# A change to a kernel

A Trainium2 kernel in raw Bass. Each change is traced through the code before it is run; then its result is given, and at the end why.

## The inputs

The reference program's inputs, by name, type and shape:

~~~text
x: float32 [8, 256, 256]
ctx_2048: float32 [8, 77, 512]
mask_BxS2_ik0: int32 [8, 77]
g_xattn: float32 [2]
g_ffn: float32 [2]
L0_xattn_b: float32 [1]
L0_ffn_gate_w: float32 [64, 256]
L0_ffn_gate_bias: float32 [64]
L0_ffn_Wg: float32 [64, 176, 256]
L0_ffn_Wu: float32 [64, 176, 256]
L0_ffn_Wd: float32 [64, 256, 176]
L0_ffn_Sg: float32 [352, 256]
L0_ffn_Su: float32 [352, 256]
L0_ffn_Sd: float32 [256, 352]
L1_xattn_w_qkv: float32 [768, 256]
L1_xattn_w_proj: float32 [256, 256]
L1_xattn_b_proj: float32 [256]
L1_ffn_norm_w: float32 [256]
L1_ffn_w1: float32 [1024, 256]
L1_ffn_w3: float32 [1024, 256]
L1_ffn_w2: float32 [256, 1024]
L1_ffn_gate_w: float32 [8, 256]
L1_ffn_a1: float32 [8, 16, 256]
L1_ffn_b1: float32 [8, 1024, 16]
L1_ffn_a3: float32 [8, 16, 256]
L1_ffn_b3: float32 [8, 1024, 16]
L1_ffn_a2: float32 [8, 16, 1024]
L1_ffn_b2: float32 [8, 256, 16]
~~~

## The kernel

This version passes the check below. Parts that the changes do not touch are left out, as marked.

~~~python
from contextlib import ExitStack
import concourse.bass as bass
from concourse import mybir
F32 = mybir.dt.float32
F32R = mybir.dt.float32r
BF16 = mybir.dt.bfloat16
FP16 = mybir.dt.float16
I32 = mybir.dt.int32
ALU = mybir.AluOpType
ACT = mybir.ActivationFunctionType
AX = mybir.AxisListType.X
P = 128
BATCH, SEQ, D = 8, 256, 256
T = BATCH * SEQ
NT = T // P
TB = SEQ // P
DC = D // P
NKEY = 77
LN_EPS, RMS_EPS = 1e-5, 1e-6
NEG, FAR = -1e30, 3e38
H0, DH0 = 8, 32
HC0 = H0 // DC
H1, DH1 = 16, 16
# ... lines 24 to 32 stand in the diff
NKP = NK1 + NK1 % 2
E0, I0, TOPK = 64, 176, 8
NG, GE, TOPG = 8, 8, 4
NGT = NT * NG
ROUTED_SCALE = 2.5
IC = I0 // 2
GU = 2 * I0
NSH = 2
WSLOT = 8
NBLK = T * TOPK // P + E0
NRUN = NBLK - 1
ROWS = T + P
RW = D + E0
YB = TOPK
F1, E1, R1 = 1024, 8, 16
ER = E1 * R1
FC1 = F1 // P
FH = F1 // 2
HF1 = FH // P
LORA_SCALE = 2.0
RAW = F1
AHEAD = 3
OHS = 4
# ... lines 56 to 58 left out
class Chain:
    def __init__(self, eng, sem):
        self.eng, self.sem, self.base, self.k = eng, sem, 0, 0
    def at(self, base):
# ... lines 63 to 71 left out
def after(eng, sem, count):
    if not (isinstance(count, int) and count <= 0):
        eng.wait_ge(sem, count)
def bass_flamingo(nc, A, out):
    with ExitStack() as ctx:
        def tensors(stack):
            return lambda name, shape, dt=F32: stack.enter_context(nc.sbuf_tensor(name, shape, dt))
        sb = tensors(ctx)
        def sem(name):
            return ctx.enter_context(nc.semaphore(name))
        def dram(name, shape, dt=F32):
            return nc.dram_tensor(name, shape, dt, kind="Internal").ap()
        n1_rows = dram("n1_rows", (ROWS, RW))
        y_rows = dram("y_rows", (NRUN * P, D))
        nE_rows = dram("nE_rows", (BATCH, P, DC * SEQ))
        x = sb("x", [P, NT, D])
        stats = sb("stats", [P, NT, 6])
        mv = sb("mv", [P, NT, 2])
        ve = sb("ve", [P, NT])
        half = sb("half", [P, NT])
        r0 = sb("r0", [P, NT])
        r1 = sb("r1", [P, NT])
        rstd = sb("rstd", [P, NT])
        rr = sb("rr", [P, NT])
        ident = sb("ident", [P, P])
        triE = sb("triE", [P, E1, E1])
# ... lines 98 to 110 stand in the diff
        veD = sb("veD", [P, 2, TB])
        r0D = sb("r0D", [P, 2, TB])
        r1D = sb("r1D", [P, 2, TB])
        rstdD = sb("rstdD", [P, 2, TB])
        done_row = sb("done_row", [1, E0], I32)
        free0 = nc.sbuf_bytes_remaining
        with ExitStack() as region:
            s = tensors(region)
            gw0 = s("gw0", [P, DC, E0])
            zero = s("zero", [P, RW])
            nB = s("nB", [P, NT, D])
            nTB = s("nTB", [P, NT, DC, P])
            gb0 = s("gb0", [P, E0])
            scores = s("scores", [P, NT, E0])
            sfc = s("sfc", [P, NGT, GE])
            t1 = s("t1", [P, NGT, GE])
            t2 = s("t2", [P, NGT, GE])
            m1 = s("m1", [P, NGT])
            m2 = s("m2", [P, NGT])
            cnt = s("cnt", [P, NGT])
            gs = s("gs", [P, NT, NG])
            rank = s("rank", [P, NGT])
# ... lines 133 to 140 left out
            nbI = s("nbI", [P, E0], I32)
# ... lines 142 to 146 left out
            slotI = s("slotI", [P, NT * TOPK], I32)
            blkI = s("blkI", [P, NT * TOPK], I32)
# ... lines 149 to 151 left out
            iotaB = s("iotaB", [P, NBLK], FP16)
            id1 = s("id1", [P, NT])
            padv = s("padv", [P, 1])
            ohP = s("ohP", [P, OHS, TOPK, P], FP16)
            ohB = s("ohB", [P, OHS, TOPK, NBLK], FP16)
            isz = s("isz", [P, NBLK])
            idf = s("idf", [P, NBLK])
            blkno = s("blkno", [P, 2])
            le = s("le", [P, 2, E0])
            eB = s("eB", [P, 2])
            size_b = free0 - nc.sbuf_bytes_remaining
        with ExitStack() as region:
            s = tensors(region)
            wqkv = s("wqkv", [P, DC, 3 * D])
            place = s("place", [P, 4, NPAR, P], F32R)
            klow = s("klow", [P, 1])
            kraw = s("kraw", [P, HP1, NKEY])
            ktmp = s("ktmp", [P, HP1, NKEY])
            nTD = s("nTD", [P, DC, SEQ])
            kqh = s("kqh", [P, 2, DC, SEQ], F32R)
            kql = s("kql", [P, 2, DC, SEQ], F32R)
            kM = s("kM", [P, 2, HP1, NKP], F32R)
            wproj = s("wproj", [P, NG1, D])
            bproj = s("bproj", [P, D])
            qP = s("qP", [P, HP1, 2, SEQ], F32R)
# ... lines 177 to 183 stand in the diff
            attU = s("attU", [P, SEQ])
            attN = s("attN", [P, NG1, SEQ])
            size_d = free0 - nc.sbuf_bytes_remaining
        with ExitStack() as region:
            s = tensors(region)
            nA = s("nA", [P, 2, DC, SEQ])
            pr = s("pr", [P, NT, E1])
            m1E = s("m1E", [P, NT])
            s1E = s("s1E", [P, NT])
            rkE = s("rkE", [P, NT * E1])
            selE = s("selE", [P, 3, NT, E1])
            wE = s("wE", [P, 2, NT])
            rho = s("rho", [P, NT])
            maskS = s("maskS", [P, 4, TB, ER])
            maskT = s("maskT", [P, 2, 4, SEQ])
            nTE = [s(f"nTE_{x}", [P, 2, DC, SEQ], F32R) for x in "hl"]
            with ExitStack() as scratch:
                gtE, eqE = (tensors(scratch)(n, [P, NT * E1, E1]) for n in ("gtE", "eqE"))
            lT = [s(f"lT_{x}", [P, 2, 2, 2, SEQ], F32R) for x in "hl"]
            gtL, eqL = (s(n, [P, 2 * TB * E1, E1]) for n in ("gtL", "eqL"))
            gT = [s(f"gT_{x}", [P, 2, 2, SEQ], F32R) for x in "hl"]
            sl = s("sl", [P, 2, SEQ])
            gg = s("gg", [P, 2, 2, SEQ])
            g2r = s("g2r", [P, SEQ])
            gsum = s("gsum", [P, 2, SEQ])
            gsT = [s(f"gsT_{x}", [P, 2, SEQ], F32R) for x in "hl"]
            um = s("um", [ER, 2, SEQ])
            yE = s("yE", [P, TB, D])
            size_f = free0 - nc.sbuf_bytes_remaining
        sb("region2", [P, max(size_b, size_d, size_f) // 4])
        free1 = nc.sbuf_bytes_remaining
        with ExitStack() as region:
            s = tensors(region)
            kA = s("kA", [P, BATCH * DC, HC0 * NKEY])
            vA = s("vA", [NKEY, BATCH, H0, DH0 + 1])
            maskI = s("maskI", [P, BATCH * NKEY], I32)
            bias0 = s("bias0", [P, BATCH, NKEY])
            bvec = s("bvec", [P, 1])
            sA = s("sA", [P, 2, H0, NKEY])
            mxA = s("mxA", [P, 2, H0])
            pA = s("pA", [P, 2, H0, NKEY])
# ... lines 225 to 230 stand in the diff
            wgu = s("wgu", [P, NSH + WSLOT, DC, GU])
            wdn = s("wdn", [IC, NSH + WSLOT, 2, D])
            xg = s("xg", [P, XS, RW])
            wS = s("wS", [P, XS])
            xT = s("xT", [P, 2, DC, P])
            sg = s("sg", [P, 2, I0])
            us = s("us", [P, 2, I0])
# ... lines 238 to 243 stand in the diff
            with ExitStack() as scratch:
                wraw = tensors(scratch)("wraw", [P, 2, RAW])
            b13_l = s("b13_l", [ER, 2, F1], F32R)
            w13 = [s(f"w13_{x}", [P, 2, DC, F1], F32R) for x in "hl"]
            aw2 = [s(f"aw2_{x}", [P, FC1, ER + D], F32R) for x in "hl"]
            b13 = [s("b13_h", [ER, 2, F1], F32R), b13_l]
            ga13 = s("ga13", [P, DC, E1 + 2 * ER])
            b2T = s("b2T", [ER, D])
            nwP = s("nwP", [P, DC])
            size_e = free1 - nc.sbuf_bytes_remaining
        with ExitStack() as region:
            s = tensors(region)
            s("before_yg", [P, 2 * RAW + 2 * 2 * DC * F1])
            yg = s("yg", [P, 2 * TB, YB, D])
            size_y = free1 - nc.sbuf_bytes_remaining
        sb("region1", [P, max(size_a, size_c, size_e, size_y) // 4])
        ps = ctx.enter_context(nc.psum_tensor("ps", [P, 8, 512], F32))
        ld_k, ld_a, ld_small, ld_b, ld_sh, ld_e = (sem(n) for n in ("ld_k", "ld_a", "ld_small", "ld_b", "ld_sh", "ld_e"))
        ld_x = [sem(f"ld_x{g}") for g in range(XG)]
        ld_d = sem("ld_d")
        dve_own, dve_sub, dve_norms, dve_turn, pool_own, pool_turn = (sem(n) for n in ("dve_own", "dve_sub", "dve_norms", "dve_turn", "pool_own", "pool_turn"))
        const_ready = sem("const_ready")
# ... lines 266 to 294 left out
        d_ck, d_n, d_p, d_ea, d_el = (sem(n) for n in ("d_ck", "d_n", "d_p", "d_ea", "d_el"))
        d_s, d_mx, d_exp, d_pt, d_eva, d_evd, d_pv, d_au, d_rec, d_rx, d_den, d_att, d_pr, d_x = (
            sem(n) for n in ("d_s", "d_mx", "d_exp", "d_pt", "d_eva", "d_evd", "d_pv", "d_au", "d_rec", "d_rx", "d_den", "d_att", "d_pr", "d_x"))
# ... lines 298 to 321 left out
        def blocks(eng, body, extra=1, load=None):
# ... lines 323 to 328 left out
            with eng.Fori(1, NBLK // BLOCKS - 1) as i:
                one_pass(BLOCKS * i, i, BLOCKS)
            one_pass(NBLK - BLOCKS, NBLK // BLOCKS - 1, BLOCKS - (NBLK - NRUN) + extra)
# ... lines 332 to 336 left out
                skip_runtime_bounds_check_because="the tables are clamped to these bounds when they are made")
            return values
        EARLY_B, LATE_B = slice(0, NT - 4), slice(NT - 4, NT)
        EARLY_E, LATE_E = slice(0, NT - 2 * TB), slice(NT - 2 * TB, NT)
        def inside(j):
            return not isinstance(j, int) or 0 <= j < NRUN
        def stores_of(q):
            return (NRUN - q + YS - 1) // YS
        STEPS = TB * H1
        CK = 3
        UNIT_AT = ((1,), (3, 4), (7, 8), (11, 12), *((k,) for k in range(14, 30, 2)))
        FIRST_UNIT_AT = ((10,), (12, 13), (16, 17), (20, 21), *((k,) for k in range(22, 30)))
        U_K, U_Q, U_V, U_ROWS = 1, 2, 3, 4
        RESTS = (U_K, U_Q)
        FIRST_BANKS = (2, 5, 6)
        def head_of(k):
            return ORDER[k // TB]
        def values_at(b, r, rows, chunks):
            return v1[rows, r, chunks, :, 0:4:3, :]
        def unit_bank(b, j):
            n = len(FIRST_BANKS) if isinstance(b, int) and b == 0 else 1
            return FIRST_BANKS[j % n], j - n
# ... lines 359 to 372 stand in the diff
        SECOND_REDUCE_AT, SECOND_SUMS_AT, SECOND_VE_AT, SECOND_RSTD_AT, SECOND_NORM_AT = (0, 1, 2, 3), (4, 4), 5, 8, 9
        PROJ_AT, RES_AT = ((6, 7), (9, 10)), (8, 11)
        E_VE_AT, E_POW_AT, E_RSTD_AT, E_NORM_AT = 12, 14, 18, (19, 20)
        E_TURN_AT, E_COPY_AT, E_LOGITS_AT, E_TAKE_AT = (23, 25), (24, 26), 27, 28
        ZERO_PIECES = 6
        E_SUMS = 1
        SELECT_AT = (1, 3, 4, 5, 6, 7, 9, 10, 12, 13, 14)
        HEAD_HIGH_AT, HEAD_HALF_AT, HEAD_TURN_AT, HEAD_RANKS_AT, HEAD_LOW_AT, HEAD_COPY_AT = 4, 19, 21, 23, 25, 27
        HEAD_BANK = 2
        E_VE, E_POW, E_NORMED, E_LOGITS, E_TAKEN, E_STEPS = 1, 2, (3, 4), 9, 10, 10
        SEL_LESS, SEL_EXP, SEL_DONE, SEL_STEPS = 1, 2, 3, 3
        def e_turned(b, r):
            return E_STEPS * b + (6 if last_batch(b) else 5 + 2 * r)
        def e_copied(b, r):
            return E_STEPS * b + (7 + r if last_batch(b) else 6 + 2 * r)
        LATE_TURN_AT, LATE_LOGITS_AT, LATE_EXP_AT = 1, 2, 5
        LATE_SELECT_AT = {4: (0,), 5: (1, 2, 3), 6: (4, 5, 6), 7: (7, 8, 9, 10)}
        def at_step(b, k):
            b, k = (b - 1, k + STEPS) if k < 0 else (b + 1, k - STEPS) if k >= STEPS else (b, k)
            return None if isinstance(b, int) and not 0 <= b < BATCH else (b, k)
        def group_end(b, k, steps):
            n = at_step(b, k - steps)
# ... lines 395 to 421 left out
        def _(sp):
# ... lines 423 to 460 left out
            with sp.Fori(1, E0 // WSLOT) as i:
                for q in range(WSLOT):
                    done = sp.value_load(done_row[0:1, bass.ds((i - 1) * WSLOT + q, 1)], min_val=NT, max_val=NT + NBLK)
# ... lines 464 to 493 left out
            def load_values(b):
                if b >= 2:
                    sp.wait_ge(d_pv, H1 * (b - 1))
                for e in range(2):
                    sp.dma_start(v1[0:NKEY, b % 2, 0, :, 3 * e, :], A["ctx"][b][:, D:2 * D].rearrange("k (p e d) -> e k p d", p=HP1, e=2)[e]).then_inc(d_cv[b % 2], 16)
# ... lines 499 to 521 left out
            for b in range(BATCH):
# ... lines 523 to 526 left out
                if b == BATCH - 1:
                    sp.wait_ge(d_p, UNITS * BATCH)
# ... lines 529 to 543 left out
            for b in range(BATCH):
# ... lines 545 to 547 left out
                sp.dma_start(out[b * SEQ:(b + 1) * SEQ, :].rearrange("(t p) d -> p t d", p=P), yE[:]).then_inc(o_st, 16)
            sp.wait_ge(o_st, 16 * BATCH)
        @block.gpsimd
        def _(pool):
# ... lines 552 to 566 left out
            own.step(pool.iota(iotaB[:], [[1, NBLK]], base=0, channel_multiplier=0, allow_small_or_imprecise_dtypes=True))
# ... lines 568 to 587 left out
            def s_sum(t, r):
                pool.wait_ge(s_y, t + 1)
                pool.wait_ge(b_n, NT)
                rows = x[:, bass.ds(t, 1), :].rearrange("p t d -> p (t d)")
                pool.tensor_tensor(rows, rows, yC[:, r, :], ALU.add).then_inc(s_add, 1)
# ... lines 593 to 605 left out
            def gather(b):
                need = pool.value_load(exp_row[0:1, b:b + 1], min_val=1, max_val=E0)
# ... lines 608 to 612 left out
                pool.indirect_dma_start(out=xg[:, b % XS, :], out_offset=None, in_=n1_rows,
                                        in_offset=bass.IndirectOffsetOnAxis(ap=idx[:, b:b + 1], axis=0)).then_inc(c_g[b % XS], 16)
# ... lines 615 to 654 left out
            own.at(own.k)
# ... lines 656 to 681 left out
            def context(b, r):
# ... lines 683 to 686 left out
                rows = kM[:, r, :, 0:NKEY]
                pool.tensor_copy(rows, kraw[:]).then_inc(d_ck, 1)
                pool.wait_ge(d_ck, CK * b + 1)
                pool.tensor_tensor(ktmp[:], rows.bitcast(F32), klow[:].unsqueeze(2).broadcast_to([P, HP1, NKEY]), ALU.mult).then_inc(d_ck, 1)
                pool.wait_ge(d_ck, CK * b + 2)
                pool.tensor_tensor(rows, kraw[:], ktmp[:], ALU.subtract).then_inc(d_ck, 1)
            def add_bias(b):
                pool.wait_ge(d_n, TB * b + TB)
                for r in range(TB):
                    rows = x[:, bass.ds(TB * b + r, 1), :].rearrange("p t d -> p (t d)")
                    pool.tensor_tensor(rows, rows, bproj[:], ALU.add).then_inc(d_bias, 1)
# ... lines 698 to 702 left out
            GATHER_STEP = STEPS // (TB * TOPK)
# ... lines 704 to 724 left out
            def pool_batch(b, s, i):
# ... lines 726 to 738 left out
                for n in range(TB * TOPK):
                    at = GATHER_STEP * n
                    if to_come(b + 3):
                        gather_in_turn(b + 3, n, STEPS * b + at)
                    if at in SUM_AFTER and b and to_come(b + 2):
                        sum_rows(b + 2, SUM_AFTER.index(at))
                    if at == (FIRST_VE_AT if b == 0 else VE_AT) and to_come(b + 2):
                        power_d(b + 7, slice(s, s + 1))
                    if at == E_POW_AT and b:
                        e_power(b - 1)
                    if (at + GATHER_STEP) % (TB * HG1) == 0:
                        g = at // (TB * HG1)
# ... lines 751 to 797 left out
        def _(act):
            act.wait_ge(ld_small, 64)
            act.activation(tg[:], gates[:], ACT.Tanh).then_inc(tanh_ready, 1)
            def a_copy_nT(t, r):
                act.wait_ge(a_t, t + 1)
                after(act, a_s, t - 1)
                act.copy(nT[:, r, :, :], ps[:, 0, 0:D].rearrange("p (c n) -> p c n", c=DC)).then_inc(a_nT, 1)
# ... lines 805 to 808 left out
            def a_copy_pT(t):
                act.wait_ge(a_pt, t + 1)
                after(act, a_o, t)
                for c in range(DC):
                    act.copy(pTA[:, c * HC0:(c + 1) * HC0, :],
# ... lines 814 to 826 left out
            def b_copy_nT(t):
                r = t % 2
                act.wait_ge(b_t, t + 1)
                act.copy(nTB[:, t, :, :], ps[:, 3 * r, 0:D].rearrange("p (c n) -> p c n", c=DC)).then_inc(b_nT, 1)
# ... lines 831 to 840 left out
            def s_copy_hT(t):
                act.wait_ge(s_th, t + 1)
                after(act, c_dn, t)
                act.copy(hT[:], ps[0:IC, 4, :].rearrange("p (f c n) -> p f c n", f=2, c=2)).then_inc(s_hT, 1)
            def numbered(n):
                rows = ohP[:, n % OHS, :, :].rearrange("p k n -> p (k n)")
                act.wait_ge(b_oh, 2 * n + 1)
                act.activation(rows, rows, ACT.Copy, scale=id1[:, n:n + 1]).then_inc(b_ohn, 1)
            def s_step(t, r, i, tiles=()):
                first = isinstance(t, int) and t == 0
                for f in range(2):
# ... lines 852 to 854 left out
                    act.copy(us[:, f, :], ps[:, 2 + f, I0:GU]).then_inc(s_u, 1)
# ... lines 856 to 877 left out
            def c_copy_xT(b, n):
# ... lines 879 to 882 left out
                act.copy(xT[:, n % 2, :, :], ps[:, n % 2, 0:D].rearrange("p (c n) -> p c n", c=DC)).then_inc(c_xT, 1)
# ... lines 884 to 909 left out
            def d_unit(b, r, j):
                act.wait_ge(d_p, UNITS * b + j + 1)
                bank, _ = unit_bank(b, j)
                two = ps[:, bank, :].rearrange("p (c n) -> p c n", c=DC)
                if j < U_K:
                    i = act.copy(nTD[:], two)
                elif j == U_K:
                    i = act.copy(kqh[:, 0, :, :], two)
                elif j == U_V:
                    for e in range(2):
                        i = act.copy(v1[:, r, 1:3, :, 3 * e, :], ps[:, bank, :].rearrange("p (t h e d) -> p t h e d", t=TB, h=HP1, e=2)[:, :, :, e, :])
                elif j == U_Q:
                    i = act.activation(kqh[:, 1, :, :], two, ACT.Copy, scale=float(DH1) ** -0.5)
                else:
                    m, p = rows_of(j)
                    if m:
                        for h in range(2):
                            rows = slice(h * (P // 2), (h + 1) * (P // 2))
                            i = act.copy(qP[rows, p:p + 2, h, :], ps[rows, bank, :].rearrange("p (c n) -> p c n", c=DC))
                    else:
                        i = act.copy(kM[:, r, p:p + 2, NKEY:NK1], two)
                i.then_inc(d_ea, 1)
            def d_softmax(b, k):
                act.wait_ge(d_mx, STEPS * b + k + 1)
                after(act, d_pt, STEPS * b + last_in_bank(k) + 1)
                act.activation(pD[:, k % AHEAD, :], ps[:, score_bank(k), 0:NK1], ACT.Exp, bias=nmx[:, k:k + 1],
                               accum_out=den[:, k // TB // HG1, head_of(k) % HG1, k % TB:k % TB + 1]).then_inc(d_exp, 1)
# ... lines 937 to 944 stand in the diff
                act.copy(attU[:], ps[:, 4, 0:SEQ]).then_inc(d_au, 1)
            def f_high_nT(b, r, i):
                act.wait_ge(f_ld[r], 16 * (i + 1))
                after(act, f_h, FC1 * (b - 1))
                act.copy(nTE[0][:, r, :, :], nA[:, r, :, :]).then_inc(f_nT, 1)
            def f_copy_masks(b, r):
                act.wait_ge(f_low, LOW_STEPS * b + LOW_TURNED)
                after(act, f_out, OUT_STEPS * (b - 1))
                act.copy(maskT[:, r, 0:2, :], ps[:, 6, :].rearrange("p (k n) -> p k n", k=2))
                act.copy(maskT[:, r, 2:4, :], ps[:, 7, :].rearrange("p (k n) -> p k n", k=2)).then_inc(f_low, 1)
            def f_high_lT(b, r):
                act.wait_ge(f_low, LOW_STEPS * b + LOW_CHOSEN)
                after(act, f_d, FC1 * (b - 1))
                act.copy(lT[0][:, r, :, :, :], lF).then_inc(f_low, 1)
            def f_copy_half():
                act.wait_ge(f_half, 1)
                act.wait_ge(d_ck, CK * BATCH)
                act.copy(maskT[:, 0, 0:2, :], ps[:, HEAD_BANK, :].rearrange("p (k n) -> p k n", k=2)).then_inc(f_half, 1)
            def f_copy_rest():
                act.wait_ge(f_low, LOW_TURNED)
                act.copy(maskT[:, 0, 2:4, :], ps[:, HEAD_BANK, :].rearrange("p (k n) -> p k n", k=2)).then_inc(f_low, 1)
            def e_exp(tiles, phase):
                act.wait_ge(e_sel, SEL_STEPS * phase + SEL_LESS)
                act.activation(pr[:, tiles, :], pr[:, tiles, :], ACT.Exp).then_inc(e_sel, 1)
            def f_head(k):
                if k == SELECT_AT[0]:
                    e_exp(EARLY_E, 0)
                if k == HEAD_HIGH_AT:
                    act.wait_ge(d_p, UNITS * BATCH)
# ... lines 974 to 995 left out
            for j in range(UNITS):
# ... lines 997 to 1001 left out
            def f_silu(b, f, second):
# ... lines 1003 to 1005 left out
                act.activation(sl[:, int(second), :], ps[:, f % 4, 0:SEQ], ACT.Silu).then_inc(f_s2 if second else f_s1, 1)
            def f_high_g(b, f):
# ... lines 1008 to 1011 left out
                act.copy(gT[0][:, f % 2, :, :], gg[:, f % 2, :, :]).then_inc(f_gh, 1)
                act.wait_ge(f_gs, n + 1)
                act.copy(gsT[0][:, f % 2, :], gsum[:, f % 2, :]).then_inc(f_gsh, 1)
# ... lines 1015 to 1032 left out
        def _(pe):
            def mm(o, lhsT, rhs, start, stop, **kw):
                return pe.matmul(o, lhsT, rhs, start=start, stop=stop, **kw)
# ... lines 1036 to 1041 left out
            def keep_busy(bank, n):
                for _ in range(n):
                    mm(ps[:, bank, 0:2 * P], ident[:], two_idents, True, True)
# ... lines 1045 to 1048 left out
            def a_scores(t, r, b):
                pe.wait_ge(a_nT, t + 1)
                after(pe, a_sub, t - 1)
                for c in range(DC):
                    last = mm(ps[:, 1 + 2 * r + c, 0:HC0 * NKEY], nT[:, r, c, :], kA[:, bass.ds(DC * b + c, 1), :], True, True)
                last.then_inc(a_s, 1)
            def a_step(t, r, i):
# ... lines 1056 to 1068 left out
                for h in range(H0):
                    if h % HC0 == 0:
                        pe.wait_ge(a_pT, 2 * t + h // HC0 + 1)
                    last = mm(ps[:, 7, h * n:(h + 1) * n], pTA[:, h, :], vA[:, bass.ds(i, 1), h, :], True, True)
# ... lines 1073 to 1092 left out
            for t in range(NT):
# ... lines 1094 to 1097 left out
                for c in range(DC):
                    last = mm(ps[:, 1 + t % 2, 0:E0], nTB[:, t, c, :], gw0[:, c, :], c == 0, c == DC - 1)
# ... lines 1100 to 1106 left out
            def transpose_rows(slot, bank, at=0):
                for c in range(DC):
                    last = pe.transpose(ps[:, bank, at + c * P:at + (c + 1) * P], xg[:, slot, c * P:(c + 1) * P], ident[:])
                return last
            def transpose_h(slot, bank, at=0):
                for c in range(2):
                    last = pe.transpose(ps[0:IC, bank, at + c * P:at + (c + 1) * P], hC[:, slot, c * IC:(c + 1) * IC], ident[:])
                return last
            def s_down(t, r):
                after(pe, s_y, t)
                pe.wait_ge(s_hT, t + 1)
                for f in range(2):
                    for c in range(2):
                        last = mm(ps[:, 6, 0:D], hT[:, f, c, :], wdn[:, f, c, :], f == 0 and c == 0, f == 1 and c == 1)
# ... lines 1121 to 1127 left out
            def s_step(t, r, i):
                first = isinstance(t, int) and t == 0
                for f in range(2):
                    after(pe, s_silu, 2 * t + f - 1)
                    after(pe, s_u, 2 * t + f - 1)
                    for c in range(DC):
                        last = mm(ps[:, 2 + f, 0:GU], nTB[:, t, c, :], wgu[:, f, c, :], c == 0, c == DC - 1)
# ... lines 1135 to 1141 left out
            def counts(half):
                for t in range(half * HT, (half + 1) * HT):
                    last = mm(ps[:, 7, 0:E0], onesb[:], selb[:, t, :], t == 0, t == NT - 1, skip_group_check=True)
                return last
            def of_tiles_ahead(half):
                for t in range(HT - 1):
                    rest = HT - 1 - t
                    last = mm(ps[:, POS[half], (t + 1) * E0:HT * E0], onesb[:],
                              selb[:, half * HT + t, :].unsqueeze(1).broadcast_to([P, rest, E0]), False, t == HT - 2, skip_group_check=True)
                return last
            def places_early():
                pe.wait_ge(b_sel, 1)
                mm(ps[:, POS[0], :], triu[:], selb[:, 0:HT, :], True, False, skip_group_check=True)
                of_tiles_ahead(0)
                for t in range(HT):
                    mm(ps[:, POS[1], :], onesb[:], selb[:, t, :].unsqueeze(1).broadcast_to([P, HT, E0]), t == 0, False, skip_group_check=True)
                counts(0)
            def places():
                pe.wait_ge(b_sel, 2)
                counts(1)
                mm(ps[:, POS[1], :], triu[:], selb[:, HT:NT, :], False, False, skip_group_check=True)
                of_tiles_ahead(1).then_inc(b_pos, 1)
            def block_rows():
                pe.wait_ge(b_eb, 1)
                for g in range(2):
                    n = min(P, NBLK - g * P)
                    last = mm(ps[0:1, 7, P * (g + 1):P * (g + 1) + n], eB[:, g:g + 1], ident[:, 0:n], True, True)
                last.then_inc(b_pos, 1)
            def onehots(t, r):
                pe.wait_ge(b_oh, 2 * t + 2)
                pe.wait_ge(b_ohn, t + 1)
                for k in range(TOPK):
                    last = mm(ps[:, POS[1], 0:NBLK], ohP[:, r, k, :], ohB[:, r, k, :], t == 0 and k == 0, t == NT - 1 and k == TOPK - 1)
# ... lines 1175 to 1192 left out
            def load_slot(j):
                if j < NRUN:
                    slots[j] = pe.value_load(slot_row[0:1, j:j + 1], min_val=NSH, max_val=NSH + WSLOT - 1)
# ... lines 1196 to 1201 left out
            def c_up(j):
# ... lines 1203 to 1206 left out
                for c in range(DC):
                    last = mm(ps[:, 2 + n % 2, 0:GU], xT[:, n % 2, c, :], wgu[:, bass.ds(slot, 1), c, :], c == 0, c == DC - 1)
                last.then_inc(c_gu, 1)
            def c_step(j):
# ... lines 1211 to 1216 left out
                if j > 0:
# ... lines 1218 to 1221 left out
                    for c in range(2):
                        last = mm(ps[:, 6 + s2, 0:D], hT[:, s2, c, :], wdn[:, bass.ds(slot, 1), c, :], c == 0, c == 1)
# ... lines 1224 to 1247 left out
            def d_unit(b, j, parts=(0, 1)):
                bank, last_unit = unit_bank(b, j)
                after(pe, d_ea, UNITS * b + last_unit + 1)
                if last_unit in RESTS:
                    pe.wait_ge(d_el, len(RESTS) * b + RESTS.index(last_unit) + 1)
                if unit_needs(j) > last_unit:
                    pe.wait_ge(d_ea, UNITS * b + unit_needs(j) + 1)
# ... lines 1255 to 1257 left out
                        for c in range(DC):
                            last = pe.transpose(ps[:, bank, (c * TB + r) * P:(c * TB + r + 1) * P], nS[:, r, c * P:(c + 1) * P], ident[:])
                elif j in (U_K, U_Q):
                    at = D if j == U_K else 0
                    for g in parts:
                        for c in range(DC):
                            last = mm(ps[:, bank, g * SEQ:(g + 1) * SEQ], wqkv[:, c, at + g * P:at + (g + 1) * P], nTD[:, c, :], c == 0, c == DC - 1)
                elif j == U_V:
                    for r in parts:
                        for c in range(DC):
                            last = mm(ps[:, bank, r * D:(r + 1) * D], nTD[:, c, r * P:(r + 1) * P], wqkv[:, c, 2 * D:3 * D], c == 0, c == DC - 1)
                else:
                    m, p0 = rows_of(j)
                    if isinstance(b, int) and b == 0:
                        pe.wait_ge(r_done, 2)
                        pe.wait_ge(d_el, 1 + m)
                    for e in range(2):
                        p = p0 + e
                        o = ps[:, bank, e * SEQ:(e + 1) * SEQ]
                        mm(o, place[:, 2 - 2 * m, p % NPAR, :], kqh[:, m, p // NPAR, :], True, False)
                        last = mm(o, place[:, 3 - 2 * m, p % NPAR, :], kql[:, m, p // NPAR, :], False, True)
                if 1 in parts:
# ... lines 1280 to 1287 stand in the diff
                mm(ps[:, score_bank(k), 0:NKP], qP[:, h // 2, h % 2, t * P:(t + 1) * P], kM[:, s, h // 2, :], True, True).then_inc(d_s, 1)
            KEYS_AT = (0, NKEY, NKEY + P)
            def d_transpose(b, k):
                pe.wait_ge(d_exp, STEPS * b + k + 1)
                after(pe, d_eva if k % 2 else d_evd, H1 * b + k // 2)
                for c, at in enumerate(KEYS_AT):
                    last = pe.transpose(ps[:, 5 + k % 2, c * P:(c + 1) * P], pD[:, k % AHEAD, at:at + P], ident[:])
                last.then_inc(d_pt, 1)
            def d_values(b, h0, s, i):
                g = h0 // HG1
                if h0 == 0:
                    pe.wait_ge(d_cv[s], 32 * (i + 1))
                pe.wait_ge(d_eva, H1 * b + h0 + HPV)
                pe.wait_ge(d_evd, H1 * b + h0 + HPV)
                if h0 % HG1 == 0:
                    after(pe, d_au, NG1 * b + g)
                for c, rows in enumerate((NKEY, P, P)):
# ... lines 1305 to 1311 stand in the diff
            def d_sums(b, g):
                pe.wait_ge(d_rx, NG1 * b + g + 1)
                after(pe, d_att, NG1 * b + g)
                if g == E_SUMS and not (isinstance(b, int) and b == 0):
                    pe.wait_ge(e_in, E_STEPS * b)
                after(pe, d_x, TB * b)
                for t in range(TB):
                    last = pe.transpose(ps[:, 3, t * P:(t + 1) * P], recX[:, t, :, :].rearrange("p h n -> p (h n)"), ident[:])
                last.then_inc(d_den, 1)
            def d_project(b, t, part):
                if part == 0:
                    pe.wait_ge(d_att, NG1 * (b + 1))
                    after(pe, d_x, TB * b + t)
                for g in range(part * NG1 // 2, (part + 1) * NG1 // 2):
                    last = mm(ps[:, 3, D:2 * D], attN[:, g, t * P:(t + 1) * P], wproj[:, g, :], g == 0, g == NG1 - 1)
                if part:
                    last.then_inc(d_pr, 1)
            def e_turn(b, r):
                pe.wait_ge(e_in, E_STEPS * b + E_NORMED[1] if r == 0 else e_copied(b, 0))
                pe.wait_ge(d_x, TB * (b + 1))
                pe.wait_ge(d_att, NG1 * (b + 1) + E_SUMS)
                for c in range(DC):
                    last = pe.transpose(ps[:, 3, D + c * P:D + (c + 1) * P], nS[:, r, c * P:(c + 1) * P], ident[:])
                last.then_inc(e_in, 1)
            def e_logits(b, bank, at):
                pe.wait_ge(ld_e, 16 * 5)
                pe.wait_ge(e_in, e_copied(b, TB - 1))
                for r in range(TB):
                    for c in range(DC):
                        last = mm(ps[:, bank, at + r * E1:at + (r + 1) * E1], nTs[:, c, r * P:(r + 1) * P], ga13[:, c, 0:E1], c == 0, c == DC - 1)
                last.then_inc(e_in, 1)
            def head_masks(kind):
                for j in range(2):
                    for t in range(TB):
                        at = j * SEQ + t * P
                        last = pe.transpose(ps[:, HEAD_BANK, at:at + P], maskS[:, kind + j, t, :], ident[:])
                return last
            def f_head(k):
                if k == HEAD_HALF_AT:
                    pe.wait_ge(d_ea, UNITS * BATCH)
# ... lines 1352 to 1359 left out
            def f_ranks(b, r, bank):
                pe.wait_ge(f_low, LOW_STEPS * b + LOW_COPIED)
                for m in range(2):
                    for c in range(DC):
                        last = mm(ps[:, bank, m * SEQ:(m + 1) * SEQ], ga13[:, c, E1 + m * ER:E1 + (m + 1) * ER],
                                  nA[:, r, c, :], c == 0, c == DC - 1)
                last.then_inc(f_low, 1)
            def split_products(o, stationary, moving, start, stop, **kw):
                for n, (a, b) in enumerate(((0, 0), (0, 1), (1, 0))):
                    last = mm(o, stationary[a], moving[b], start and n == 0, stop and n == 2, **kw)
                return last
            def f_base(b, r, f, m):
                for c in range(DC):
                    split_products(ps[:, f % 4, m * SEQ:(m + 1) * SEQ], [w[:, m, c, f * P:(f + 1) * P] for w in w13],
                                   [n[:, r, c, :] for n in nTE], m == 0 and c == 0, False, skip_group_check=True)
            def d_batch(b, s, i):
                for k in range(STEPS):
# ... lines 1377 to 1380 left out
                    if n and (n[1] + 1) % (TB * HPV) == 0:
                        d_values(n[0], n[1] // TB + 1 - HPV, s if k >= VALUES_AFTER else 1 - s, i)
                    if n := group_end(b, k, DEN_AT):
                        d_sums(*n)
                    for t in range(TB):
                        if k in PROJ_AT[t] and not (isinstance(b, int) and b == 0):
                            d_project(b - 1, t, PROJ_AT[t].index(k))
                    for j, steps in enumerate(unit_at(b)):
                        if k in steps and not last_batch(b):
                            d_unit(b + 1, j, (steps.index(k),) if len(steps) > 1 else (0, 1))
                    if not (isinstance(b, int) and b == 0):
                        if k in E_TURN_AT:
                            e_turn(b - 1, E_TURN_AT.index(k))
# ... lines 1394 to 1398 left out
            for j in range(UNITS):
# ... lines 1400 to 1403 left out
            d_values(BATCH - 1, H1 - HPV, 1, 0)
# ... lines 1405 to 1410 left out
            pe.wait_ge(d_exp, TB * H1 * BATCH)
# ... lines 1412 to 1420 left out
            pe.wait_ge(d_eva, H1 * BATCH)
            pe.wait_ge(d_evd, H1 * BATCH)
# ... lines 1423 to 1429 left out
            def f_masks(b):
# ... lines 1431 to 1433 left out
                for kind in range(4):
                    for t in range(TB):
                        at = (kind % 2) * SEQ + t * P
                        last = pe.transpose(ps[:, 6 + kind // 2, at:at + P], maskS[:, kind, t, :], ident[:])
                last.then_inc(f_low, 1)
            def f_low_rank(r, f, m, which):
                return split_products(ps[:, f % 4, m * SEQ:(m + 1) * SEQ], [w[:, m, f * P:(f + 1) * P] for w in b13],
# ... lines 1441 to 1475 left out
            def f_low_out(b):
                pe.wait_ge(f_out, OUT_STEPS * b + OUT_ADDED)
                for t in range(TB):
                    last = mm(ps[:, 4, t * D:(t + 1) * D], um[:, 0, t * P:(t + 1) * P], b2T[:], False, True, skip_group_check=True)
# ... lines 1480 to 1504 left out
        def _(dve):
            own, sub, norms = Chain(dve, dve_own), Chain(dve, dve_sub), Chain(dve, dve_norms)
            total = [0]
            def begin():
                own.at(total[0])
            def end():
                total[0] += own.k
                own.at(total[0])
            def per_tile(t, n):
                own.at(total[0] + n * t)
# ... lines 1515 to 1569 left out
            def a_less_max(t, r, b):
                dve.wait_ge(a_s, t + 1)
                after(dve, a_exp, t - 1)
                sub.at(2 * t)
# ... lines 1574 to 1579 left out
            def a_step(t, r, i):
# ... lines 1581 to 1585 left out
                own.at(total[0] if first else total[0] + 3 * t - 1)
# ... lines 1587 to 1716 left out
            blk_slot = slot_row[:]
            own.link(dve.tensor_scalar(blk_slot, ps[0:1, 7, P:P + NBLK], float(E0 - 1), None, ALU.min))
            own.step(dve.tensor_scalar(exp_row[:], blk_slot, 1.0, None, ALU.add))
# ... lines 1720 to 1736 left out
            def onehots(t, r):
                after(dve, b_ohu, t - OHS + 1)
                rows_of_a_tile(ohP[:, r, :, :], iotaP, parH, t, P).then_inc(b_oh, 1)
                rows_of_a_tile(ohB[:, r, :, :], iotaB, blkH, t, NBLK).then_inc(b_oh, 1)
# ... lines 1741 to 1747 left out
            own.link(dve.tensor_scalar(isz[:], ps[:, 5, 0:NBLK], 0.0, None, ALU.is_equal))
            own.link(dve.scalar_tensor_tensor(out=idf[:], in0=isz[:], scalar=padv[:, 0:1], in1=ps[:, 5, 0:NBLK], op0=ALU.mult, op1=ALU.add))
            dve.tensor_scalar(idx[:], idf[:], -1.0, None, ALU.add).then_inc(b_idx, 1)
# ... lines 1751 to 1765 left out
            def clear(n):
                if n < 2:
                    dve.memset(v1[:, n, :, :, :, :], 0.0).then_inc(d_zero, 1)
# ... lines 1769 to 1772 left out
            def load_experts(j):
                regs["expert"] = table(dve, exp_row, j, BLOCKS, 1, E0)
# ... lines 1775 to 1785 left out
            def e_norm(b, r):
                dve.wait_ge(d_p, min(UNITS * (b + 2) + 1, UNITS * BATCH))
                after(dve, e_in, E_STEPS * b)
                norm(TB * b + r, r, rr).then_inc(e_in, 1)
            def e_copy(b, r, bank, at):
# ... lines 1791 to 1793 left out
                dve.tensor_tensor(nTs[:, :, r * P:(r + 1) * P], ps[:, bank, at:at + D].rearrange("p (c n) -> p c n", c=DC),
                                  nwP[:].unsqueeze(2).broadcast_to([P, DC, P]), ALU.mult).then_inc(e_in, 1)
            def e_take(b, bank, at):
                dve.wait_ge(e_in, E_STEPS * b + E_LOGITS)
                dve.tensor_copy(lg[:, TB * b:TB * (b + 1), :], ps[:, bank, at:at + TB * E1].rearrange("p (t e) -> p t e", t=TB)).then_inc(e_in, 1)
# ... lines 1799 to 1855 left out
            def d_sum(b, s, r):
                t = TB * b + r
                sub.at(sum_step(b) + r)
# ... lines 1859 to 1863 left out
            def d_ve(b, s):
                sub.at(sum_step(b) + TB)
                sub.wait()
                for r in range(TB):
                    sub.step(dve.bn_aggr(mvD[:, s, r, :], stD[:, s, r, :]))
                sub.wait()
                dve.tensor_scalar(veD[:, s, :], mvD[:, s, :, 1], LN_EPS, None, ALU.add).then_inc(ve_ready, 1)
            def d_rstd(b, s):
                sub.at(sum_step(b) + 2 * TB)
                newton(pow_ready, b + 5, r0D[:, s, :], r1D[:, s, :], veD[:, s, :], rstdD[:, s, :], 1.0, sub)
            def d_norm(b, s):
                for r in range(TB):
                    after(dve, d_p, UNITS * (b - 1) + 1)
                    after(dve, e_in, E_STEPS * (b - 2))
                    dve.tensor_scalar(nS[:, r, None, :], x[:, bass.ds(TB * b + r, 1), :], mvD[:, s, r, 0:1],
                                      rstdD[:, s, r:r + 1], ALU.subtract, ALU.mult).then_inc(d_n, 1)
            def d_rest(b, j):
                dve.wait_ge(d_ea, UNITS * b + j + 1)
                m = int(j == U_Q)
                dve.scalar_tensor_tensor(out=kql[:, m, :, :], in0=ps[:, unit_bank(b, j)[0], :].rearrange("p (c n) -> p c n", c=DC),
                                         scalar=float(DH1) ** -0.5 if m else 1.0, in1=kqh[:, m, :, :].bitcast(F32),
                                         op0=ALU.mult, op1=ALU.subtract).then_inc(d_el, 1)
            def d_max(b, k):
                dve.wait_ge(d_s, STEPS * b + k + 1)
                dve.tensor_reduce(nmx[:, k:k + 1], ps[:, score_bank(k), 0:NK1], AX, ALU.max, negate=True).then_inc(d_mx, 1)
# ... lines 1889 to 1896 stand in the diff
                dve.reciprocal(rec[:, g, :, :], den[:, g, :, :]).then_inc(d_rec, 1)
            def d_att_out(b, g):
                dve.wait_ge(d_au, NG1 * b + g + 1)
                dve.wait_ge(d_den, NG1 * b + g + 1)
                after(dve, d_pr, TB * b)
                dve.tensor_tensor(attN[:, g, :], attU[:], ps[:, 3, 0:SEQ], ALU.mult).then_inc(d_att, 1)
            def d_residual(b, r):
                t = TB * b + r
                own.at(total[0] + t)
                dve.wait_ge(d_pr, t + 1)
                dve.wait_ge(d_bias, t + 1)
                dve.scalar_tensor_tensor(out=x[:, bass.ds(t, 1), :], in0=ps[:, 3, None, D:2 * D], scalar=tg[:, 1:2],
                                         in1=x[:, bass.ds(t, 1), :], op0=ALU.mult, op1=ALU.add).then_inc(d_x, 1)
                dve.wait_ge(d_x, t + 1)
                own.step(tile_stats(t))
            def second_batch(k):
                if k in SECOND_REDUCE_AT:
                    d_reduce(1, 1, *divmod(SECOND_REDUCE_AT.index(k), 2))
                for r in range(TB):
                    if k == SECOND_SUMS_AT[r]:
                        d_sum(1, 1, r)
                if k == SECOND_VE_AT:
                    d_ve(1, 1)
# ... lines 1920 to 1933 left out
            def f_low_in(b, r, bank):
                dve.wait_ge(f_low, LOW_STEPS * b + LOW_RANKS)
                both = ps[:, bank, :].rearrange("p (m n) -> p m n", m=2)
                for which, kind in enumerate((0, 2)):
                    last = dve.tensor_tensor(lF[:, which, :, :], both, maskT[:, r, kind, None, :].broadcast_to([P, 2, SEQ]), ALU.mult)
                last.then_inc(f_low, 1)
            def d_batch(b, r, i):
                for k in range(STEPS):
# ... lines 1942 to 1953 left out
                    if to_come(b + 2):
                        reduce_at, sums_at, ve_at = (FIRST_REDUCE_AT, FIRST_SUMS_AT, FIRST_VE_AT) if b == 0 else (REDUCE_AT, SUMS_AT, VE_AT)
                        if k in reduce_at and b == 0:
                            d_reduce(b + 2, r, *divmod(reduce_at.index(k), 2))
                        if k in sums_at:
                            d_sum(b + 2, r, sums_at.index(k))
# ... lines 1960 to 1968 left out
                    if last_batch(b):
                        if k == SELECT_AT[0]:
                            dve.wait_ge(d_p, UNITS * BATCH)
                            dve.wait_ge(d_s, STEPS * (BATCH - 1))
                        if k in SELECT_AT:
                            select(EARLY_E, 0, gtE, eqE, SELECT_AT.index(k))
# ... lines 1975 to 1982 left out
            dve.memset(ps[:, 4, 0:SEQ], 0.0).then_inc(d_zero, 1)
            dve.wait_ge(s_add, NT)
            def first_halves():
                begin()
                for h, arrived, rows in ((0, k_half, ysum[:, 1, :]), (1, k_ld[1], yg[:, 1, 0, :])):
                    dve.wait_ge(arrived, 16 * HALF_ROWS)
                    own.link(dve.tensor_reduce(rows, yg[:, 1, h * HALF_ROWS:(h + 1) * HALF_ROWS, :].rearrange("p k d -> p d k"), AX, ALU.add))
# ... lines 1990 to 2015 left out
            def f_gated(b, f, second):
# ... lines 2017 to 2020 left out
                dve.tensor_tensor(gg[:, f % 2, int(second), :], sl[:, int(second), :], ps[:, f % 4, SEQ:2 * SEQ], ALU.mult).then_inc(f_g2 if second else f_g1, 1)
# ... lines 2022 to 2075 left out
def kernel(**inputs):
# ... lines 2077 to 2136 left out
    return r.results[0]["out"].reshape(BATCH, SEQ, D)
~~~

## The check

Each version is built for the chip and then run in the instruction-level simulator with its race detector on. The run must end, and the outputs must be finite and agree with the reference within bounds. A version can fail by a data race, a semaphore race, a deadlock, NaN or inf, wrong values, a read of memory that it has not written, or a refusal by the build. The simulator fills memory that was never written with NaN and refuses most reads of bytes that still belong to an earlier tile.

## Change 1, to the kernel above

~~~diff
--- before.py
+++ after.py
@@ -24,9 +24,11 @@
 HP1 = H1 // 2
 NPAR = P // (2 * DH1)
 HG1 = 8
-HPV = 2
+HPV = 4
 HQ = P // 32
-ORDER = [4 * g + h for g in range(H1 // 4) for h in (0, 2, 1, 3)]
+ORDER = [8 * g + 2 * q + e for g in range(H1 // 8) for e in range(2) for q in range(HQ)]
+PT_SLOTS = 5
+PT_SLOT = (0, 1, 2, 3, 4, 0, 2, 3, 1, 0, 3, 4, 2, 1, 3, 4)
 NG1 = H1 // HG1
 UNITS = 4 + HP1
 NK1 = NKEY + SEQ
@@ -98,13 +100,9 @@
         gates = sb("gates", [P, 4])
         tg = sb("tg", [P, 4])
         nS = sb("nS", [P, 2, D])
-        nT = sb("nT", [P, 2, DC, P])
         nTs = sb("nTs", [P, DC, SEQ])
         lg = sb("lg", [P, NT, E1])
-        idx = sb("idx", [P, NBLK], I32)
-        slot_row = sb("slot_row", [1, NBLK], I32)
         slotG = sb("slotG", [P, NT * TOPK], I32)
-        exp_row = sb("exp_row", [1, NBLK], I32)
         ysum = sb("ysum", [P, 2 * TB, D])
         stD = sb("stD", [P, 2, TB, 6])
         mvD = sb("mvD", [P, 2, TB, 2])
@@ -177,7 +175,7 @@
             v1 = s("v1", [P, 2, 3, HP1, 4, DH1])
             nmx = s("nmx", [P, TB * H1])
             pD = s("pD", [P, AHEAD, NK1])
-            pT = s("pT", [P, 2 * HPV, 3, SEQ])
+            pT = s("pT", [P, PT_SLOTS, 3, SEQ])
             den = s("den", [P, NG1, HG1, TB])
             rec = s("rec", [P, NG1, HG1, TB])
             recX = s("recX", [P, TB, HG1, P // HG1])
@@ -225,6 +223,7 @@
             pTA = s("pTA", [NKEY, H0, P])
             recA = s("recA", [P, H0])
             oA = s("oA", [P, H0, DH0])
+            nT = s("nT", [P, 2, DC, P])
             size_a = free1 - nc.sbuf_bytes_remaining
         with ExitStack() as region:
             s = tensors(region)
@@ -238,6 +237,9 @@
             hC = s("hC", [P, 2, I0])
             hT = s("hT", [IC, 2, 2, P])
             yC = s("yC", [P, 4, D])
+            idx = s("idx", [P, NBLK], I32)
+            slot_row = s("slot_row", [1, NBLK], I32)
+            exp_row = s("exp_row", [1, NBLK], I32)
             size_c = free1 - nc.sbuf_bytes_remaining
         with ExitStack() as region:
             s = tensors(region)
@@ -359,14 +361,18 @@
         def unit_needs(j):
             return -1 if j < U_K else U_K - 1 if j < U_ROWS else U_Q if rows_of(j)[0] else U_K
         VALUES_AFTER = 2
+        ROWS_NEEDED_AT = (0, 4, 16, 20)
         SCORE_BANKS = (0, 1, 7)
+        def pT_before(n):
+            same = [m for m in range(n) if PT_SLOT[m] == PT_SLOT[n]]
+            return same[-1] if same else max(m for m in range(H1) if PT_SLOT[m] == PT_SLOT[n]) - H1
         def score_bank(k):
             return SCORE_BANKS[k % AHEAD]
         def last_in_bank(k):
             return k - AHEAD if k >= AHEAD else max(n for n in range(STEPS) if n % AHEAD == k) - STEPS
         def rows_of(j):
             is_q = 1 - (j - U_ROWS) % 2
-            return 1 - is_q if j >= UNITS - 2 else is_q, 2 * ((j - U_ROWS) // 2)
+            return 1 - is_q if j >= UNITS - 4 else is_q, 2 * ((j - U_ROWS) // 2)
         REC_AT, COPY_AT, DEN_AT, ATT_AT = 0, 3, 5, 6
         REDUCE_AT, SUMS_AT, VE_AT, RSTD_AT = (9, 11, 14, 16), (13, 15), 20, 28
         FIRST_REDUCE_AT, FIRST_SUMS_AT, FIRST_VE_AT = (11, 13, 16, 18), (15, 20), 22
@@ -937,8 +943,8 @@
             def d_copy_pT(b, k):
                 h, t = k // TB, k % TB
                 act.wait_ge(d_pt, STEPS * b + k + 1)
-                after(act, d_pv, H1 * b + h - 2 * HPV + 1)
-                act.copy(pT[:, h % (2 * HPV), :, t * P:(t + 1) * P], ps[:, 5 + k % 2, 0:3 * P].rearrange("p (c n) -> p c n", c=3)).then_inc(d_eva, 1)
+                after(act, d_pv, H1 * b + pT_before(h) + 1)
+                act.copy(pT[:, PT_SLOT[h], :, t * P:(t + 1) * P], ps[:, 5 + k % 2, 0:3 * P].rearrange("p (c n) -> p c n", c=3)).then_inc(d_eva, 1)
             def d_copy_group(b, g):
                 act.wait_ge(d_pv, H1 * b + HG1 * (g + 1))
                 after(act, d_att, NG1 * b + g)
@@ -1280,8 +1286,8 @@
                     last.then_inc(d_p, 1)
             def d_scores(b, k, s):
                 h, t = head_of(k), k % TB
-                if k % (TB * 4) == 0:
-                    pe.wait_ge(d_ea, UNITS * b + U_ROWS + 2 * (k // (TB * 4)) + 2)
+                if k in ROWS_NEEDED_AT:
+                    pe.wait_ge(d_ea, UNITS * b + U_ROWS + 2 * ROWS_NEEDED_AT.index(k) + 2)
                 if k == 0:
                     pe.wait_ge(d_ck, CK * (b + 1))
                 after(pe, d_exp, STEPS * b + last_in_bank(k) + 1)
@@ -1305,7 +1311,7 @@
                     for n in range(h0, h0 + HPV):
                         h = ORDER[n]
                         at = 32 * (h // 2 % HQ)
-                        last = mm(ps[at:at + 32, 4, 0:SEQ], v1[0:rows, s, c, h // 2, 2 * (h % 2):2 * (h % 2) + 2, :].rearrange("p a d -> p (a d)"), pT[0:rows, n % (2 * HPV), c, :],
+                        last = mm(ps[at:at + 32, 4, 0:SEQ], v1[0:rows, s, c, h // 2, 2 * (h % 2):2 * (h % 2) + 2, :].rearrange("p a d -> p (a d)"), pT[0:rows, PT_SLOT[n], c, :],
                                   c == 0 and h % 2 == 0, c == 2 and h % 2 == 1, skip_group_check=True)
                         if c == 2:
                             last.then_inc(d_pv, 1)
@@ -1889,8 +1895,8 @@
             def d_copy_pT(b, k):
                 h, t = k // TB, k % TB
                 dve.wait_ge(d_pt, STEPS * b + k + 1)
-                after(dve, d_pv, H1 * b + h - 2 * HPV + 1)
-                dve.tensor_copy(pT[:, h % (2 * HPV), :, t * P:(t + 1) * P], ps[:, 5 + k % 2, 0:3 * P].rearrange("p (c n) -> p c n", c=3)).then_inc(d_evd, 1)
+                after(dve, d_pv, H1 * b + pT_before(h) + 1)
+                dve.tensor_copy(pT[:, PT_SLOT[h], :, t * P:(t + 1) * P], ps[:, 5 + k % 2, 0:3 * P].rearrange("p (c n) -> p c n", c=3)).then_inc(d_evd, 1)
             def d_rec_group(b, g):
                 dve.wait_ge(d_exp, STEPS * b + TB * HG1 * (g + 1))
                 after(dve, d_rx, NG1 * (b - 1) + g + 1)
~~~

### Trace

1. Hunks in order.
 - Constants: `HPV` 2→4, a new `ORDER`, `PT_SLOTS = 5`, and the table `PT_SLOT`.
 - Persistent SBUF: `nT`, `idx`, `slot_row`, `exp_row` leave it.
 - Region D: `pT` goes from 4 to 5 slots.
 - Region A gains `nT` at its end. Region C gains `idx`, `slot_row`, `exp_row` at its end.
 - Helpers: `ROWS_NEEDED_AT`, `pT_before`, and `rows_of` swaps q and k for `j >= UNITS - 4`.
 - ACT `d_copy_pT`: slot and `d_pv` wait.
 - PE `d_scores`: `d_ea` waits. PE `d_values`: slot.
 - DVE `d_copy_pT`: the same as on ACT.

2. `ORDER` is [0,2,4,6,1,3,5,7,8,10,12,14,9,11,13,15]. The first eight are still heads 0–7, so `den[:, k // TB // HG1, head_of(k) % HG1, ...]` and `d_copy_group` keep their groups.

3. PSUM bank 4 in `d_values`. For `h0 = 0` the heads 0,2,4,6 go to partitions 0, 32, 64, 96, each starting at `c == 0 and h % 2 == 0`. Could one start clear another's partial sum? The Trainium skill states that `first_mm` clears only the bank in the written 32-partition quadrants, so four quadrants are independent. For `h0 = 4`, heads 1,3,5,7 accumulate with no start onto the same quadrants, using the zero-padded `v1` half. At `h0 = 8`, `after(pe, d_au, NG1 * b + g)` holds the new starts until bank 4 was copied. Closed.

4. `pT` slots by group: heads 0–3 use 0,1,2,3; 4–7 use 4,0,2,3; 8–11 use 1,0,3,4; 12–15 use 2,1,3,4. No repeat within a group, so four heads are held together.

5. Overwrites of `pT`. `pT_before` gives: n=5→0, 6→2, 7→3, 8→1, 9→5, 10→7, 11→4, 12→6, 13→8, 14→10, 15→11. Across batches: n=0→9−16=−7, 1→−3, 2→−4, 3→−2, 4→−1. Each is the latest earlier user. The wait is `d_pv >= 16*b + m + 1`; `d_pv` rises in n order at `c == 2`, the last read of that slot. Matmuls complete in program order by the skill's TensorE page, so the count proves head m's reads ended. For b=1, n=0 the wait is 10: head 9 of batch 0. Correct.

6. Can these waits deadlock? Values are called when `(n[1] + 1) % (TB * HPV) == 0`. The line defining n is left out, but `VALUES_AFTER = 2` selects the batch parity, consistent with a lag of two: groups fall at steps 9, 17, 25 and 1 of the next batch. Group 0–3 needs copies through step 7. Head 4 (steps 8,9) waits only on the previous batch. Head 5's copy, step 10, needs the group issued at step 9. `d_transpose(12)` is the first transpose that needs copy 10, and it comes later on PE. The same holds for heads 9 (step 18 after 17), 13 (26 after 25) and 1 of the next batch (2 after 1). `d_copy_group(b, 0)` at step 18 wants `d_pv` 8, supplied by step 17. After the loop, `d_values(BATCH - 1, H1 - HPV, 1, 0)` now covers heads 12–15; step 25 covered 8–11. No cycle in the printed lines.

7. Rows needed by scores. Pairs per n are 0,1,2,3,0,1,2,3,4,5,6,7,4,5,6,7. Pair 2 first appears at k=4, pair 4 at k=16, pair 6 at k=20. The waits at 0,4,16,20 ask for `UNITS*b` plus 6, 8, 10, 12, i.e. units through 5, 7, 9, 11. Each unit pair holds q and k of two head pairs in either order, so the counts suffice.

8. `qP` has one copy; are q units early? New q units: j=4 (pairs 0,1), 6 (2,3), 9 (4,5), 11 (6,7).
 - Last reading steps are 11, 15, 27, 31.
 - `UNIT_AT` puts the units at 14, 18, 24, 28; `FIRST_UNIT_AT` at 22, 24, 27, 29.
 - The tight ones are 24 against 27 and 28 against 31, both exactly `AHEAD = 3`.
 - The `d_scores` call is in lines left out; three rotating score banks imply scores issued three steps ahead. The old schedule had the same distance for pairs 6,7 (q unit at 28, reads through 31).
 - With the scores ahead of the unit on PE, the unit's `d_p` follows them by in-order completion, and ACT's `act.wait_ge(d_p, UNITS * b + j + 1)` closes it.
 - `kM` alternates by batch, so k units at 22 and 26 do not touch the slot being read.

9. Operand readiness after the swap. At b=0, j=8 is k: `pe.wait_ge(d_el, 1 + m)` waits 1; j=9 waits 2. For later b, `d_unit` 2 and 3 have already waited for both rests. `unit_needs` follows `rows_of`. Fine.

10. `nT` in region A. Bytes before it: 19712+8448+2464+2464+4+4928+64+4928+4096+32+1024 = 48164, ending at 50212, apart from padding. In region C, `wgu` takes 28160 and `wdn` ends at 48640, so `nT` overlaps the last `wdn` slot and the first `xg` slots. `xg` is filled by a gather indexed by `idx`, which depends on the routing of all tiles, hence on every `a_scores`. The last `wdn` slot already overlapped `pTA` and `oA`, whose final use comes after `a_scores(15)`; the waits on its loads are left out, but any wait that covers `oA` covers `nT`. Printed uses of `nT` are only in phase A.

11. `idx`, `slot_row`, `exp_row` in region C. They start at 61056 + 1284·XS, XS being on a line left out, above region A's end, so writing them late in routing hits no A buffer. Could region Y or E overwrite them while read? `yg` covers 40960–73728, but filling it needs rows of `y_rows` from all blocks, whose work follows the reads of these tables. `b13_h` at 65536 lies inside `yg`'s range and is later still. `ga13` starts at 73728; the three tables end at 63360 + 1284·XS, below it for XS up to 8. That bound is unprinted, as are the load waits. Writers come before readers: `blk_slot`, `exp_row[:]` and `idx[:]` on DVE, then `b_idx`.

12. Space: persistent drops 2048 + 3·768 = 4352 B. `pT` grows 3072 B, at most that much in region2. Region1 is set by `size_e` (about 76872 B) unless XS exceeds 10, so the total does not grow.

13. Region2 aliasing: `pT` starts near 86752 and what follows moves by 3072. Region F ends near 71 KB, so phase F overlaps none of the shifted buffers; earlier D buffers do not move.

14. No fault was found. The riskiest new access is ACT's write of `qP` for pairs 4,5 by unit 9 at step 24, closed by the `d_p` wait behind scores three steps ahead. Next is the region C placement of `exp_row`, closed through the dependence of `yg` on all blocks. The forecast is a pass, with residual doubt over a data race in lines left out.

Verdict before the run: it passes the check (chance of passing: 83 in 100).

### Result

The version passed the check. It also gave the right result on a Trainium2 chip.

## Why change 1 passed

A near version failed with a data race:

~~~text
RaceCondition: Single-core race (core 0)
WRITE(qP) without proper synchronization with prior op READ(qP) which is PE instruction #2740, but this WRITE is only synchronized with PE instructions through #2739.
Prior Instruction I-18664 :  PE Matmult wait:S[d_exp]>=R[PE_tmp_18661] out=[dt.float32@ps_set+3584:[[4096, 128], [1, 334]]] in=[dt.float32r@kM_set+4342:[[5344, 128], [1, 334]], dt.float32r@qP_set+2816:[[4096, 128], [1, 128]]] start_tensor_calc=True stop_tensor_calc=True tile_size=(128, 128) tile_position=(0, 0)  update:S[d_s]++1
[cut]
~~~

From that version to this one:

~~~diff
--- before.py
+++ after.py
@@ -373,5 +373,5 @@
         def rows_of(j):
             is_q = 1 - (j - U_ROWS) % 2
-            return 1 - is_q if j >= UNITS - 2 else is_q, 2 * ((j - U_ROWS) // 2)
+            return 1 - is_q if j >= UNITS - 4 else is_q, 2 * ((j - U_ROWS) // 2)
         REC_AT, COPY_AT, DEN_AT, ATT_AT = 0, 3, 5, 6
         REDUCE_AT, SUMS_AT, VE_AT, RSTD_AT = (9, 11, 14, 16), (13, 15), 20, 28
~~~

The riskiest access is ACT's `act.copy(qP[rows, p:p + 2, h, :], ...)` for the next batch, because `qP` has one copy. The new `ORDER` gives pairs 4 and 5 to n = 8, 9, 12, 13, so their last scores are k = 24 to 27; in the old order they were 20 to 23.

With `UNITS - 2`, unit j = 8 is the query unit for pairs 4 and 5, and `UNIT_AT` places it at step 22. With `UNITS - 4`, units 8 and 9 swap: keys at step 22, queries at 24.

The message fits the near version. Offset 2816 = 5·512 + 256 is pair 5, second head, t = 0; the `kM` offset 4342 = 13·334 is slot 1, pair 5; ps+3584 is bank 7. That is k = 26. PE order protects only reads before the unit's matmuls, and the write was ordered only through #2739, one instruction short of #2740. The unnamed writer is likely unit 8's ACT copy.

With scores three steps ahead, step 22 has issued through k = 25 and step 24 through 27. The old kernel's unit 8 at step 22 was safe because its last read was k = 23. The rule, from code and message: the write must be ordered behind the last score reading that pair, for instance by a `d_p` wait from a unit behind that score.

The trace in hindsight. The forecast was right. Step 8 decided it: it found `qP` single, listed the last reading steps 11, 15, 27 and 31, and set unit 9 at step 24 against 27.

Step 8's three-step lead was inferred from unprinted call lines; the message fits it, and the simulator pass finds no race there. Step 6's value steps, step 10's load waits, and step 11's `XS` and table-reuse order also rested on left-out lines; in the simulator the pass shows no race or deadlock there. Step 13 compared the shifted buffers with region F only and left out region B, which shares the same space.

To carry over. When a change reorders the heads that read a single-copy operand, recompute the last read of each part and check that the unit refilling that part is issued behind it on the reading engine.
